# A change to a kernel

A Trainium2 kernel in raw Bass. Each change is traced through the code before it is run; then its result is given, and at the end why.

## The inputs

From the reference program:

~~~python
kernel_name = 'mk_adaln_d1_jaxref_r8_2fb08e'
~~~

The reference program's inputs, by name, type and shape:

~~~text
L0_attn_x: float32 [8, 1024, 128]
L0_attn_enc_q: float32 [8, 128, 16]
L0_attn_enc_v: float32 [8, 128, 16]
L0_attn_metric_w1: float32 [128, 64]
L0_attn_metric_b1: float32 [64]
L0_attn_metric_w2: float32 [64, 128]
L0_attn_metric_b2: float32 [128]
L0_attn_base_metric: float32 [8, 16]
L0_attn_hebb_U: float32 [8, 16, 4]
L0_attn_hebb_V: float32 [8, 4, 16]
L0_attn_decoder: float32 [128, 128]
L0_ffn_Wr: float32 [8, 128]
L0_ffn_A: float32 [8, 64, 128]
L0_ffn_Bw: float32 [8, 128, 64]
L0_c: float32 [8, 128]
L0_wmod: float32 [128, 768]
~~~

## The kernel

This version passes the check below. Parts that the changes do not touch are left out, as marked.

~~~python
from contextlib import ExitStack
import numpy as np
import concourse.bass as bass
from concourse import mybir
ALU = mybir.AluOpType
ACT = mybir.ActivationFunctionType
F32 = mybir.dt.float32
BF16 = mybir.dt.bfloat16
AX_X = mybir.AxisListType.X
P = 128
NB, T, D = 8, 1024, 128
NH, HD = 8, 16
WIN, TOPK = 64, 32
RANK = 4
NE, ER = 8, 64
NR, NG = 4, 2
TP = T + WIN
CH = P
NCH = NB * T // CH
CPB = T // CH
HALF = 512
VD = HD + 1
SW = 3 * WIN + 2 * HD
BIG = 1e30
GONE = -1e4
EPS_LN = 1e-5
GATE2 = 0.2 * 0.2
C_ID = 0
C_MASK = C_ID + P
C_UNF = C_MASK + SW
C_ROW = C_UNF + 2 * WIN
C_SELN = C_ROW + 3
C_SELQ = C_SELN + NG * NH
C_SELE = C_SELQ + NR * HD
C_BLK = C_SELE + HD
C_EXP = C_BLK + NG * NR
C_END = C_EXP + NE * ER
# ... lines 38 to 44 left out
    before = np.where(j > i, 0.0, BIG)
    none = np.zeros_like(own)
    first, middle, last = np.where(late, none, before), np.where(late, before, own), np.where(late, own, none)
# ... lines 48 to 65 left out
def adaln_block(nc, x, encq, encv, w1, b1, w2, b2, base, hebu, hebv, dec, wr, amat, bmat, cin, wmod, consts, out):
    ctx = ExitStack()
    def sb(name, shape, dt=F32):
        return ctx.enter_context(nc.sbuf_tensor(name, shape, dt))
    def sem(name):
        return ctx.enter_context(nc.semaphore(name))
    with ctx:
        con = sb("con", [P, C_END])
        encq_sb = sb("encq_sb", [P, NG, P])
        encv_sb = sb("encv_sb", [P, P])
# ... lines 76 to 85 left out
        b_sb = sb("b_sb", [P, 4, D])
# ... lines 87 to 89 left out
        ident = con[:, C_ID:C_ID + P]
# ... lines 91 to 98 left out
        g_b = sb("g_b", [P, NB, D])
# ... lines 100 to 127 left out
        mI = sb("mI", [P, 4, D])
        gate_er = sb("gate_er", [P, 4, NB])
        bsc = big[:].rearrange("p a s (b d) -> p (a s) b d", b=NB)
        hst = sb("hst", [P, 2, 3 * WIN])
        tst = sb("tst", [P, 2, NR, NG, CH])
        sst = sb("sst", [P, 2, NG, SW])
# ... lines 134 to 139 left out
        vst = sb("vst", [P, 4, NH, 2, VD])
# ... lines 141 to 156 left out
        x2 = sb("x2", [P, 2, D])
        st_c = sb("st_c", [P, 6])
        mv_c = sb("mv_c", [P, 2, 2])
        lv_c = sb("lv_c", [P, 1])
        rs_c = sb("rs_c", [P, 2])
        n_c = sb("n_c", [P, 2, D])
        h2T = sb("h2T", [P, 2, CH])
        yo = sb("yo", [P, 2, D])
        psD = ctx.enter_context(nc.psum_tensor("psD", [P, 4, 512], F32))
        psW = ctx.enter_context(nc.psum_tensor("psW", [P, 2, 512], F32))
        psC = ctx.enter_context(nc.psum_tensor("psC", [P, 512], F32))
        psX = ctx.enter_context(nc.psum_tensor("psX", [P, 512], F32))
        pH = psD[:].rearrange("p r (g x) -> p (r g) x", g=NG)
        pQH = pH[:, :, 3 * WIN:SW]
        pV = pH[:, :, SW:SW + 2 * HD]
        pC = psC[:, 0:NH * 2 * VD]
        pO = psX[:, 2 * P:3 * P]
        pAtt = psX[:, 3 * P:4 * P]
        pN2 = psX[:, 0:P]
        pY = psX[:, P:2 * P]
        pN = psW[0:NH, 0, 0:3 * WIN]
# ... lines 178 to 219 left out
        r0_dve = sem("r0_dve")
        r0_pe = sem("r0_pe")
        gb_free = sem("gb_free")
        bsc_ready = sem("bsc_ready")
        pG_ready = sem("pG_ready")
        gatew_ready = sem("gatew_ready")
        gb_ready = sem("gb_ready")
        ones_set = sem("ones_set")
        waits_alone = sem("waits_alone")
        opnd_ready = sem("opnd_ready")
        s_ready = sem("s_ready")
        pn_ready = sem("pn_ready")
        nst_ready = sem("nst_ready")
        rows_in = [sem("rows_in0"), sem("rows_in1")]
        dist_ready = sem("dist_ready")
        outer_ready = sem("outer_ready")
        d2_ready = sem("d2_ready")
        ln_done = sem("ln_done")
        key_ready = sem("key_ready")
        vst_ready = sem("vst_ready")
        qhs_ready = sem("qhs_ready")
        picked = sem("picked")
# ... lines 242 to 245 left out
        wts_ready = sem("wts_ready")
        c_ready = sem("c_ready")
# ... lines 248 to 265 left out
        rsc_ready = sem("rsc_ready")
        nc_ready = sem("nc_ready")
        pn2_ready = sem("pn2_ready")
# ... lines 269 to 272 left out
        def need(eng, s, value):
            if isinstance(value, int) and value <= 0:
                return
            eng.wait_ge(s, value)
        def wait_alone(eng, s, value):
            if isinstance(value, int) and value <= 0:
                return
            eng.wait_ge(s, value)
            if not isinstance(value, int):
                eng.sem_inc(waits_alone, 1)
        ROWS_IN = 16 * (1 + NR + NG + NR)
        FIRST, LAST = -3, NCH + 2
        LOOP0, LOOP1, UNROLL = 5, 58, 4
        def steps(eng, step, routing=None):
            for i in range(FIRST, LOOP0):
                if routing and i <= 1:
                    routing(i)
                step(i, i % UNROLL)
            with eng.Fori(LOOP0, LOOP1, UNROLL) as i0:
                for u in range(UNROLL):
                    step(i0 + u, (LOOP0 + u) % UNROLL)
            for i in range(LOOP1 + UNROLL - 1, LAST + 1):
                step(i, i % UNROLL)
        def there(i, off):
            return not isinstance(i, int) or 0 <= i + off < NCH
        def column(k):
            return k * CH + (k // CPB) * WIN
        block = ctx.enter_context(nc.Block())
        @block.sync
        def _(sync):
            xh = x.rearrange("(n c p) d -> p n c d", c=4, p=P)
            for n in range(2):
                sync.dma_start(xp[:, n], xh[:, n]).then_inc(xp_in[n], 16)
            sync.dma_start(c_sb[:], cin).then_inc(c_in, 16)
            sync.dma_start(wmod_sb[:], wmod).then_inc(c_in, 16)
            sync.dma_start(con[:], consts).then_inc(con_in, 16)
            sync.dma_start(encq_sb[:], encq).then_inc(wq_in, 16)
            for dst, src in ((encv_sb, encv), (w1_sb, w1), (b1_sb, b1), (w2_sb, w2), (b2_sb, b2), (base_sb, base),
                             (hebu_sb, hebu), (hebv_sb, hebv), (dec_sb, dec), (wr_sb, wr), (a_sb, amat), (b_sb, bmat)):
                sync.dma_start(dst[:], src).then_inc(wts_in, 16)
            sync.dma_start(x0_sb[:], x.rearrange("(b t) d -> b t d", b=NB)[:, 0, :]).then_inc(wts_in, 16)
            for n in range(2, 4):
                sync.dma_start(xp[:, n], xh[:, n]).then_inc(xp_in[n], 16)
            with sync.Fori(4, 2 * NB - 3, 4) as n0:
                for u in range(4):
                    sync.wait_ge(xn_ready, n0 - 3 + u)
                    sync.dma_start(xp[:, u], xh[:, bass.ds(n0 + u, 1)].squeeze(1)).then_inc(xp_in[u], 16)
            xc = x.rearrange("(n p) d -> p n d", p=P)
            oc = out.rearrange("(n p) d -> p n d", p=P)
            def step(i, ph):
                k = i - 3
                if there(i, -3):
                    s = (ph - 3) % 2
                    sync.wait_ge(yo_ready, k + 1)
                    sync.dma_start(oc[:, bass.ds(k, 1)].squeeze(1), yo[:, s]).then_inc(out_in[s], 16)
                k, s = i + 3, (ph + 3) % 2
                if there(i, 3):
                    c0 = column(k)
                    need(sync, dist_ready, k - 1)
                    sync.dma_start(hst[:, s], hT_all[:, bass.ds(c0, 3 * WIN)]).then_inc(rows_in[s], 16)
                    for r in range(NR):
                        rows = slice(32 * r, 32 * r + HD + 1)
                        sync.dma_start(tst[rows, s, r], qT_all[rows, :, bass.ds(c0 + WIN, CH)]).then_inc(rows_in[s], 16)
                    sync.wait_ge(nst_ready, k + 1)
                    for g in range(NG):
                        sync.dma_start(sst[HD:P:32, s, g, 0:3 * WIN], nst[g:NH:NG, s]).then_inc(rows_in[s], 16)
                    for r in range(NR):
                        sync.dma_start(tst[32 * r + HD + 1:32 * r + HD + 2, s, r], nst[NG * r:NG * (r + 1), s, WIN:3 * WIN]).then_inc(rows_in[s], 16)
                k = i + 1
                if there(i, 1):
                    need(sync, att_ready, k - 3)
                    sync.dma_start(xs[:, (ph + 1) % 4], xc[:, bass.ds(k, 1)].squeeze(1)).then_inc(xs_in[(ph + 1) % 4], 16)
            sync.wait_ge(pads_ready, 2 * NB)
            sync.wait_ge(q_ready, 4 * NB)
            sync.wait_ge(hT_ready, 2 * NB)
            sync.wait_ge(ones_set, 7)
            steps(sync, step)
            for s in range(2):
                sync.wait_ge(out_in[s], 16 * NCH // 2)
        @block.gpsimd
        def _(pool):
            links = [0]
            def link(ins):
                links[0] += 1
                ins.then_inc(pool_chain, 1)
                pool.wait_ge(pool_chain, links[0])
# ... lines 359 to 388 left out
            def step(i, ph):
                k, s, s4 = i - 2, ph % 2, (ph - 2) % 4
                if there(i, -2):
                    q, hb = qh[:, s4, :, 0:HD], qh[:, s4, :, HD:2 * HD]
                    h3 = "p (h e) -> p h e"
                    pool.wait_ge(rnn_ready, k + 1)
                    nc.gpsimd.tensor_tensor(hsc[:], gat[:, s], rnn[:, s], ALU.mult).then_inc(mix_step, 1)
                    pool.wait_ge(mix_step, 4 * k + 1)
                    nc.gpsimd.tensor_tensor(t2[:].rearrange(h3, h=NH), hb, hsc[:].unsqueeze(2).broadcast_to([P, NH, HD]),
                                            ALU.mult).then_inc(mix_step, 1)
                    pool.wait_ge(rden_ready, k + 1)
                    nc.gpsimd.tensor_tensor(t1[:].rearrange(h3, h=NH), cst[:, s, :, 0:HD],
                                            rden[:, s].unsqueeze(2).broadcast_to([P, NH, HD]), ALU.mult).then_inc(mix_step, 1)
                    pool.wait_ge(mix_step, 4 * k + 3)
                    nc.gpsimd.tensor_tensor(t1[:], t1[:], t2[:], ALU.add).then_inc(mix_step, 1)
                    pool.wait_ge(mix_step, 4 * k + 4)
                    need(pool, po_ready, k - 1)
                    nc.gpsimd.tensor_tensor(osp[:, s].rearrange(h3, h=NH), t1[:].rearrange(h3, h=NH), q,
                                            ALU.mult).then_inc(osp_ready, 1)
                k, s, s4 = i - 1, (ph - 1) % 2, (ph - 1) % 4
                if there(i, -1):
                    need(pool, wt_ready, 8 * (k - 1))
                    for w in range(2):
                        pool.wait_ge(wsel_ready, 2 * k + 1 + w)
                        heads = slice(4 * w, 4 * w + 4)
                        nc.gpsimd.tensor_tensor(
                            wun[:, s, heads].rearrange("p h (v j) -> p h v j", v=2),
                            work[:, s].rearrange("p (h j) -> p h j", h=NH)[:, heads].unsqueeze(2).broadcast_to([P, 4, 2, WIN]),
                            unf.unsqueeze(1).broadcast_to([P, 4, 2, WIN]), ALU.mult).then_inc(w_ready, 1)
                k, s = i - 1, (ph - 1) % 2
                if there(i, -1):
                    wait_alone(pool, n2_ready, k + 1)
                    nc.gpsimd.tensor_scalar(gat[:, s], n2[:, s], GATE2, 0.1, ALU.is_gt, ALU.mult).then_inc(n2g_ready, 1)
                    nc.gpsimd.tensor_scalar(n2g[:, s], n2[:, s], 1e-18, None, ALU.max).then_inc(n2g_ready, 1)
                k, s = i + 3, (ph + 3) % 2
                if there(i, 3):
                    b, c0 = k // CPB, column(k)
                    wait_alone(pool, dist_ready, k - 1)
                    win = qT_all[:, :, bass.ds(c0, 3 * WIN)]
                    nc.gpsimd.tensor_tensor(sst[:, s, :, 0:3 * WIN], win, aS[:, :, bass.ds(b, 1)].broadcast_to([P, NG, 3 * WIN]),
                                            ALU.mult).then_inc(s_ready, 1)
                    pool.wait_ge(s_ready, k + 1)
                    wait_alone(pool, pn_ready, k - 1)
                    nc.gpsimd.tensor_tensor(sqs[:, s], sst[:, s, :, 0:3 * WIN], win, ALU.mult).then_inc(opnd_ready, 1)
                k, s4 = i, ph % 4
                if there(i, 0):
                    pool.wait_ge(qhs_ready, k + 1)
                    need(pool, n2_ready, k)
                    nc.gpsimd.tensor_tensor(qsq[:].rearrange("p (h e) -> p h e", h=NH), qh[:, s4, :, 0:HD], qh[:, s4, :, 0:HD],
                                            ALU.mult).then_inc(qsq_ready, 1)
            def routing(i):
                if i == 1:
                    pool.wait_ge(gb_ready, 2)
            steps(pool, step, routing)
        @block.scalar
        def _(act):
            act.preload_act_table_set("natural_log_exp_and_others")
            act.wait_ge(c_in, 32)
            nc.scalar.activation(ec[:], c_sb[:], ACT.Exp, scale=-1.0).then_inc(ec_ready, 1)
            act.wait_ge(pmod_ready, 1)
            nc.scalar.activation(modT[:].rearrange("p j b -> p (j b)"), psC[:, 0:6 * NB], ACT.Copy).then_inc(modT_ready, 1)
            act.wait_ge(pmod_ready, 2)
            for j in range(2):
                nc.scalar.activation(modn[:, j * 384:(j + 1) * 384], psW[0:NB, j, 0:384], ACT.Copy).then_inc(modn_ready, 1)
            act.wait_ge(bias_set, 4)
            act.wait_ge(modT_ready, 2)
            act.wait_ge(con_in, 16)
            def invstd(n, u):
                act.wait_ge(mv_ready, 4 * n + 4)
                nc.scalar.activation(rs_p[:, u], mv_p[:, u, :, 1], ACT.Ln, bias=bias[:, 0:1]).then_inc(lnv_p, 1)
                act.wait_ge(lnv_p, n + 1)
                nc.scalar.activation(rs_p[:, u], rs_p[:, u], ACT.Exp, scale=-0.5).then_inc(rs_ready, 1)
            def columns(n):
                return bass.ds((n // 2) * TP + WIN + (n % 2) * HALF, HALF)
            def to_hT(n, u):
                b = n // 2
                act.wait_ge(pT_ready, n + 1)
                nc.scalar.activation(hT_all[:, columns(n)], psW[:, u % 2], ACT.Identity, bias=modT[:, 0, bass.ds(b, 1)],
                                     scale=modT[:, 1, bass.ds(b, 1)]).then_inc(hT_ready, 1)
            def to_q(n, u):
                for g in range(NG):
                    act.wait_ge(pq_ready, 2 * n + g + 1)
                    nc.scalar.activation(qT_all[:, g, columns(n)], psD[:, 2 * (u % 2) + g], ACT.Relu,
                                         bias=con[:, C_ROW + 2:C_ROW + 3],
                                         accum_out=qsum[:, g, u % 2, bass.ds(n // 2, 1)]).then_inc(q_ready, 1)
# ... lines 474 to 509 left out
            def routing(i):
                if i == -3:
                    act.wait_ge(r0_dve, 4)
                    nc.scalar.activation(s8[:, 7, 0:1], s8[:, 6, 1:2], ACT.Ln, bias=bias[0:NB, 0:1]).then_inc(r0_act, 1)
                    act.wait_ge(r0_act, 5)
                    nc.scalar.activation(s8[:, 7, 1:2], s8[:, 7, 0:1], ACT.Exp, scale=-0.5).then_inc(r0_act, 1)
                if i == -2:
                    act.wait_ge(r0_dve, 7)
                    nc.scalar.activation(s8[:, 11], s8[:, 8], ACT.Exp, bias=s8[:, 10, 0:1]).then_inc(r0_act, 1)
            def step(i, ph):
# ... lines 520 to 528 left out
                if there(i, 1):
                    act.wait_ge(dist_ready, k + 1)
                    need(act, picked, 16 * (k - 2) + 4)
                    e = key[:, s].rearrange("p (h j) -> p h j", h=NH)
                    nc.scalar.activation(e[0:WIN], pH[0:WIN, :, 0:WIN], ACT.Relu).then_inc(outer_ready, 1)
                if there(i, -2):
                    act.wait_ge(po_ready, i - 1)
                    nc.scalar.activation(oT[:, ph % 2], pO, ACT.Copy).then_inc(oT_ready, 1)
                if there(i, 1):
                    nc.scalar.activation(e[WIN:P], pH[WIN:P, :, 2 * WIN:3 * WIN], ACT.Relu).then_inc(outer_ready, 1)
                def to_wts(w):
                    if there(i, -1):
                        act.wait_ge(wt_ready, 8 * (i - 1) + 4 * w + 4)
                        need(act, c_ready, i - 2)
                        nc.scalar.activation(wts[:, (ph - 1) % 2, 4 * w:4 * w + 4].rearrange("p h t -> p (h t)"), psW[:, w],
                                             ACT.Copy).then_inc(wts_ready, 1)
                to_wts(0)
                if there(i, -2):
                    act.wait_ge(att_ready, i - 1)
                    nc.scalar.activation(x2[:, ph % 2], pAtt, ACT.Copy).then_inc(x2_ready, 1)
                k, s, s4 = i + 1, (ph + 1) % 2, (ph + 1) % 4
                if there(i, 1):
                    need(act, c_ready, k - 3)
                    nc.scalar.activation(vst[:, s4, :, :, 0:HD], pV.rearrange("p h (v e) -> p h v e", v=2),
                                         ACT.Relu).then_inc(vst_ready, 1)
                    need(act, osp_ready, k - 3)
                    nc.scalar.activation(qh[:, s4], pQH, ACT.Copy).then_inc(qhs_ready, 1)
                to_wts(1)
                k, s = i - 3, (ph - 3) % 2
                if there(i, -3):
                    b = k // CPB
                    act.wait_ge(pn2_ready, k + 1)
                    need(act, y_ready, k - 1)
                    nc.scalar.activation(h2T[:, s], pN2, ACT.Identity, bias=modT[:, 3, bass.ds(b, 1)],
# ... lines 563 to 575 left out
                if there(i, -1):
                    act.wait_ge(c_ready, k + 1)
                    need(act, osp_ready, k - 1)
                    pc = pC.rearrange("p (h v e) -> p h v e", h=NH, v=2)
# ... lines 580 to 586 left out
                if there(i, -2):
                    act.wait_ge(mvc_ready, k + 1)
                    nc.scalar.activation(lv_c[:], mv_c[:, s, 1:2], ACT.Ln, bias=bias[:, 0:1]).then_inc(lnc_done, 1)
                    act.wait_ge(lnc_done, k + 1)
                    nc.scalar.activation(rs_c[:, s:s + 1], lv_c[:], ACT.Exp, scale=-0.5).then_inc(rsc_ready, 1)
                k, s = i + 3, (ph + 3) % 2
                if there(i, 3):
                    act.wait_ge(pn_ready, k + 1)
                    need(act, rows_in[s], ROWS_IN * (k // 2))
                    nc.scalar.activation(nst[:, s], pN, ACT.Copy).then_inc(nst_ready, 1)
            steps(act, step, routing)
        @block.vector
        def _(dve):
            links = [0]
            def link(ins):
                links[0] += 1
                ins.then_inc(dve_chain, 1)
                dve.wait_ge(dve_chain, links[0])
# ... lines 605 to 624 left out
            def stats(n, u):
                dve.wait_ge(xp_in[u], 16 * (n // 4) + 16)
                for c in range(4):
                    v.bn_stats(st_p[:, u, c], xp[:, u, c]).then_inc(st_ready, 1)
                for c in range(4):
                    wait_alone(dve, st_ready, 4 * n + c + 1)
                    v.bn_aggr(mv_p[:, u, c], st_p[:, u, c]).then_inc(mv_ready, 1)
            def normalise(n, u):
                dve.wait_ge(rs_ready, n + 1)
                need(dve, pT_ready, n - 1)
                for c in range(4):
                    last = v.tensor_scalar(xn[:, u % 2, c], xp[:, u, c], mv_p[:, u, c, 0:1],
                                           rs_p[:, u, c:c + 1], ALU.subtract, ALU.mult)
                last.then_inc(xn_ready, 1)
            def every_8th(b):
                dve.wait_ge(q_ready, 4 * b + 4)
                v.tensor_reduce(qsum8[:, :, bass.ds(b, 1)], qT_all[:, :, bass.ds(b * TP + WIN, T // 8, step=8)],
                                AX_X, ALU.add).then_inc(qsum8_ready, 1)
            stats(0, 0)
            stats(1, 1)
            normalise(0, 0)
            stats(2, 2)
            normalise(1, 1)
            with dve.Fori(2, 2 * NB - 5, 4) as n0:
                for u in range(4):
                    n = n0 + u
                    stats(n + 1, (u + 3) % 4)
                    normalise(n, (u + 2) % 4)
                    if u % 2 == 1:
                        every_8th((n0 + u - 3) // 2)
            stats(2 * NB - 1, 3)
            normalise(2 * NB - 2, 2)
            normalise(2 * NB - 1, 3)
            every_8th(NB - 2)
            every_8th(NB - 1)
            link(v.tensor_tensor(sig[:], qsum[:, :, 0], qsum[:, :, 1], ALU.add))
            link(v.tensor_scalar(sig[:], sig[:], 1.0 / T, None, ALU.mult))
            dve.wait_ge(qsum8_ready, NB)
            v.scalar_tensor_tensor(out=sig[:], in0=qsum8[:], scalar=0.5 * 8 / T, in1=sig[:], op0=ALU.mult,
                                   op1=ALU.add).then_inc(sig_ready, 1)
            def gate_weights(pr):
                dve.wait_ge(pgate_ready, pr + 1)
                two = slice(2 * pr, 2 * pr + 2)
                gate_ps = psC[:].rearrange("p (b u d) -> p b u d", b=2, u=2)
                v.tensor_tensor(dec_b[:, two], dec_sb[:].unsqueeze(1).broadcast_to([P, 2, D]), gate_ps[:, :, 0], ALU.mult)
                v.tensor_copy(g_b[:, two], gate_ps[:, :, 1]).then_inc(gatew_ready, 1)
            dve.wait_ge(wts_in, 16 * 13)
            gate_weights(0)
# ... lines 673 to 676 left out
            link(v.tensor_reduce(s8[:, 0], z8[:, 3].rearrange(h3, h=NH), AX_X, ALU.add))
            v.tensor_scalar(s8[:, 1], s8[:, 0], 1e-18, None, ALU.max).then_inc(r0_dve, 1)
            link(v.tensor_scalar(s8[:, 4], s8[:, 0], GATE2, 0.1, ALU.is_gt, ALU.mult))
            gate_weights(1)
# ... lines 681 to 723 left out
            def routing(i):
                if i == -1:
                    dve.wait_ge(r0_pe, 4)
                    lg = s8[:, 8]
                    link(v.tensor_copy(lg, psX[0:NB, 144:144 + NE]))
                    link(v.max(s8[:, 9], lg))
                    v.tensor_scalar(s8[:, 10, 0:1], s8[:, 9, 0:1], -1.0, None, ALU.mult).then_inc(r0_dve, 1)
                    link(v.tensor_scalar(s8[:, 12], lg, s8[:, 9, 1:2], None, ALU.is_gt))
                    link(v.tensor_scalar(s8[:, 13], lg, s8[:, 9, 1:2], None, ALU.is_equal))
                    link(v.tensor_copy(s8[:, 14], s8[:, 13]))
                    for sh in (1, 2, 4):
                        link(v.tensor_copy(s8[:, 15], s8[:, 14]))
                        link(v.tensor_tensor(s8[:, 14, sh:NE], s8[:, 14, sh:NE], s8[:, 15, 0:NE - sh], ALU.add))
                    link(v.tensor_reduce(s8[:, 16, 0:1], s8[:, 12], AX_X, ALU.add))
                    link(v.tensor_scalar(s8[:, 16, 1:2], s8[:, 16, 0:1], -1.0, 2.0, ALU.mult, ALU.add))
                    link(v.tensor_scalar(s8[:, 17], s8[:, 14], s8[:, 16, 1:2], None, ALU.is_le))
                    link(v.tensor_tensor(s8[:, 17], s8[:, 17], s8[:, 13], ALU.mult))
                    link(v.tensor_tensor(s8[:, 17], s8[:, 17], s8[:, 12], ALU.add))
                    dve.wait_ge(r0_act, 7)
                    link(v.tensor_tensor(s8[:, 18], s8[:, 11], s8[:, 17], ALU.mult))
                    link(v.tensor_reduce(s8[:, 19, 0:1], s8[:, 18], AX_X, ALU.add))
                    link(v.reciprocal(s8[:, 19, 1:2], s8[:, 19, 0:1]))
                    v.tensor_scalar(s8[:, 20], s8[:, 18], s8[:, 19, 1:2], None, ALU.mult).then_inc(r0_dve, 1)
                    dve.wait_ge(r0_pe, 5)
                    v.tensor_copy(gateT[:], psX[0:NE, 152:152 + NB]).then_inc(r0_dve, 1)
                    dve.wait_ge(r0_pe, 6)
                    link(v.tensor_copy(gate_er[:].rearrange("p k b -> p (k b)"), psX[:, 160:160 + 4 * NB]))
                if i == 0:
                    for kt in range(4):
                        v.tensor_tensor(bsc[:, kt], b_sb[:, kt].unsqueeze(1).broadcast_to([P, NB, D]),
                                        gate_er[:, kt].unsqueeze(2).broadcast_to([P, NB, D]), ALU.mult).then_inc(bsc_ready, 1)
                if i == 1:
                    for half, bank in enumerate((psC, psX)):
                        four = slice(4 * half, 4 * half + 4)
                        dve.wait_ge(pG_ready, half + 1)
                        link(v.tensor_tensor(mI[:], bank[:].rearrange("p (b d) -> p b d", b=4),
                                             ident.unsqueeze(1).broadcast_to([P, 4, D]), ALU.add))
                        v.tensor_tensor(g_b[:, four], g_b[:, four], mI[:], ALU.mult).then_inc(gb_ready, 1)
                        if half == 0:
                            dve.wait_ge(gb_ready, 1)
            def rounds(i, ph, rnd, between=None, late=None):
                s = ph % 2
                src = key[:, s] if rnd == 0 else work[:, s]
                for half in range(2):
                    wait_alone(dve, picked, 16 * i + 4 * (rnd - 1) + 3 + half)
                    for h in range(4 * half, 4 * half + 4):
                        last = v.max(m8[:, h], src[:, h * WIN:(h + 1) * WIN])
                    last.then_inc(picked, 1)
                if between:
                    between()
                for half in range(2):
                    wait_alone(dve, picked, 16 * i + 4 * rnd + 1 + half)
                    if late and half == 1:
                        late()
                    for h in range(4 * half, 4 * half + 4):
                        cols = slice(h * WIN, (h + 1) * WIN)
                        last = v.match_replace(work[:, s, cols], m8[:, h], src[:, cols], GONE)
                    last.then_inc(picked, 1)
            def step(i, ph):
                if there(i, 0):
                    dve.wait_ge(key_ready, i + 1)
                    rounds(i, ph, 0, lambda: wait_alone(dve, w_ready, 2 * (i - 1)))
                k, s = i - 3, (ph - 3) % 2
                if there(i, -3):
                    dve.wait_ge(rsc_ready, k + 1)
                    need(dve, pn2_ready, k - 1)
                    v.tensor_scalar(n_c[:, s], x2[:, s], mv_c[:, s, 0:1], rs_c[:, s:s + 1], ALU.subtract,
                                    ALU.mult).then_inc(nc_ready, 1)
                k, s = i - 1, (ph - 1) % 2
                if there(i, -1):
                    dve.wait_ge(qsq_ready, k + 1)
                    need(dve, n2g_ready, 2 * (k - 1))
                    v.tensor_reduce(n2[:, s], qsq[:].rearrange("p (h e) -> p h e", h=NH), AX_X, ALU.add).then_inc(n2_ready, 1)
                if there(i, 0):
                    rounds(i, ph, 1)
                k, s = i + 1, (ph + 1) % 2
                if there(i, 1):
                    dve.wait_ge(qhs_ready, k + 1)
                    e = key[:, s].rearrange("p (h j) -> p h j", h=NH)
                    v.scalar_tensor_tensor(out=e, in0=pH[:, :, WIN:2 * WIN], scalar=0.0, in1=e, op0=ALU.max, op1=ALU.min).then_inc(d2_ready, 1)
                if there(i, 0):
                    rounds(i, ph, 2)
                if there(i, -2):
                    dve.wait_ge(x2_ready, i - 1)
                    v.bn_stats(st_c[:], x2[:, ph % 2]).then_inc(stc_ready, 1)
                def between():
                    if there(i, -2):
                        wait_alone(dve, stc_ready, i - 1)
                        v.bn_aggr(mv_c[:, ph % 2], st_c[:]).then_inc(mvc_ready, 1)
                    if there(i, -1):
                        s = (ph - 1) % 2
                        dve.wait_ge(cst_ready, 2 * i)
                        need(dve, rden_ready, i - 2)
                        v.tensor_scalar(den[:, s], cst[:, s, :, HD], 1e-8, None, ALU.add).then_inc(den_done, 1)
                def late():
                    if there(i, -1):
                        dve.wait_ge(den_done, i)
                        v.reciprocal(rden[:, (ph - 1) % 2], den[:, (ph - 1) % 2]).then_inc(rden_ready, 1)
                if there(i, 0):
                    rounds(i, ph, 3, between, late)
                else:
                    between()
                    late()
            steps(dve, step, routing)
        @block.tensor
        def _(pe):
# ... lines 830 to 846 left out
            def to_pT(n, u):
                pe.wait_ge(xn_ready, n + 1)
                need(pe, hT_ready, n - 1)
                for c in range(4):
                    last = nc.tensor.transpose(psW[:, u % 2, c * P:(c + 1) * P], xn[:, u % 2, c], ident)
                last.then_inc(pT_ready, 1)
            def to_pq(n, u):
                pe.wait_ge(hT_ready, n + 1)
                for g in range(NG):
                    mm(psD[:, 2 * (u % 2) + g], encq_sb[:, g],
                       hT_all[:, bass.ds((n // 2) * TP + WIN + (n % 2) * HALF, HALF)],
                       start=True, stop=True).then_inc(pq_ready, 1)
# ... lines 859 to 869 left out
            def gate_rows(pr):
                pe.wait_ge(gates_n_ready, 1)
                need(pe, gatew_ready, pr)
                for j in range(2):
                    last = mm(psC[:, j * 256:(j + 1) * 256], con[0:NB, 2 * pr + j:2 * pr + j + 1].broadcast_to([NB, P]),
                              gn[:].rearrange("b u d -> b (u d)"), start=True, stop=True)
                last.then_inc(pgate_ready, 1)
# ... lines 877 to 885 left out
            for g in range(NG):
                o = psW[0:NB, 1, 0:256].rearrange("p (a r g e) -> p a r g e", a=2, r=NR, g=NG)[:, :, :, g]
                mm(o, qT_all[:, g, first], selheb[:, g].rearrange("p a (r e) -> p a r e", r=NR), start=True, stop=True)
            mm(psW[0:NB, 1, 256:384], hT_all[:, first], encv_sb[:], start=True, stop=True).then_inc(p0_ready, 1)
            pe.wait_ge(h1_ready, 1)
            for g in range(NG):
# ... lines 892 to 894 left out
            pe.wait_ge(z_ready, 1)
            pe.wait_ge(r0_dve, 2)
            nc.tensor.transpose(psX[:, 128:128 + NB], z8[:, 6], con[0:NB, 0:NB]).then_inc(r0_pe, 1)
            gate_rows(2)
            pe.wait_ge(r0_dve, 3)
            mm(psX[0:NB, 256:384], o0T[:], dec_sb[:], start=True, stop=True).then_inc(r0_pe, 1)
            gate_rows(3)
            pe.wait_ge(r0_dve, 5)
            nc.tensor.transpose(psX[:, 136:136 + NB], z8[:, 8], con[0:NB, 0:NB]).then_inc(r0_pe, 1)
            pe.wait_ge(bf_set, 2)
            pe.wait_ge(ones_set, 7)
            def routing(i):
                if i == -2:
                    pe.wait_ge(r0_dve, 6)
                    mm(psX[0:NB, 144:144 + NE], h0T[:], wr_sb[:], start=True, stop=True).then_inc(r0_pe, 1)
                    pe.wait_ge(r0_dve, 8)
                    nc.tensor.transpose(psX[0:NE, 152:152 + NB], s8[:, 20], con[0:NB, 0:NB]).then_inc(r0_pe, 1)
                    pe.wait_ge(r0_dve, 9)
                    for kt in range(4):
                        last = mm(psX[:, 160 + kt * NB:160 + (kt + 1) * NB], con[0:NE, C_EXP + kt * P:C_EXP + (kt + 1) * P],
                                  gateT[:], start=True, stop=True)
                    last.then_inc(r0_pe, 1)
                if i == 1:
                    pe.wait_ge(bsc_ready, 4)
                    pe.wait_ge(gatew_ready, NB // 2)
                    for half, bank in enumerate((psC, psX)):
                        for kt in range(4):
                            last = mm(bank[:], a_sb[:, kt], bsc[:, kt, 4 * half:4 * half + 4].rearrange("p b d -> p (b d)"),
                                      start=(kt == 0), stop=(kt == 3))
                        last.then_inc(pG_ready, 1)
                    pe.wait_ge(gb_ready, 2)
            def bank_of(r):
                return psD[:, r].rearrange("p (g x) -> p g x", g=NG)
            def distances(s, r):
                mm(bank_of(r)[:, :, 0:SW], ident_bf[:], mask_bf[:].unsqueeze(1).broadcast_to([P, NG, SW]), start=True,
                   stop=False, skip_group_check=True)
                for g in range(NG):
                    mm(bank_of(r)[:, g, 0:SW], tst[:, s, r, g], sst[:, s, g], start=False, stop=(g == NG - 1),
                       skip_group_check=True)
            def step(i, ph):
                s = ph % 2
                if there(i, -2):
                    pe.wait_ge(osp_ready, i - 1)
                    need(pe, yo_ready, i - 3)
                    nc.tensor.transpose(pO, osp[:, s], ident).then_inc(po_ready, 1)
                def weights_T(w):
                    k, s = i - 1, (ph - 1) % 2
                    if there(i, -1):
                        pe.wait_ge(w_ready, 2 * k + 1 + w)
                        if w == 0:
                            need(pe, nst_ready, min(k + 4, NCH) if isinstance(k, int) else k + 4)
                        need(pe, wts_ready, 2 * k - 1 + w)
                        for h in range(4 * w, 4 * w + 4):
                            nc.tensor.transpose(psW[:, w, (h % 4) * P:(h % 4 + 1) * P], wun[:, s, h],
                                                ident).then_inc(wt_ready, 1)
                weights_T(0)
                s, x4 = ph % 2, (ph - 2) % 4
                if there(i, -2):
                    k = i - 2
                    pe.wait_ge(xs_in[x4], 16 * (k // 4) + 16)
                    pe.wait_ge(oT_ready, k + 1)
                    mm(pAtt, ident, xs[:, x4], start=True, stop=False)
                    mm(pAtt, oT[:, s], dec_b[:, bass.ds(k // CPB, 1)].squeeze(1), start=False, stop=True).then_inc(att_ready, 1)
                weights_T(1)
                k, s = i - 3, (ph - 3) % 2
                if there(i, -3):
                    pe.wait_ge(nc_ready, k + 1)
                    need(pe, x2_ready, min(k + 2, NCH) if isinstance(k, int) else k + 2)
                    nc.tensor.transpose(pN2, n_c[:, s], ident).then_inc(pn2_ready, 1)
                k, s, s4 = i - 1, (ph - 1) % 2, (ph - 1) % 4
                if there(i, -1):
                    need(pe, cst_ready, 2 * k)
                    pe.wait_ge(vst_ready, k + 1)
                    for h in range(NH):
                        if h % 4 == 0:
                            pe.wait_ge(wts_ready, 2 * k + 1 + h // 4)
                        last = mm(pC[:, h * 2 * VD:(h + 1) * 2 * VD], wts[:, s, h],
                                  vst[:, s4, h].rearrange("p v e -> p (v e)"), start=True, stop=True)
                    last.then_inc(c_ready, 1)
                k, s = i - 3, (ph - 3) % 2
                if there(i, -3):
                    pe.wait_ge(h2T_ready, k + 1)
                    mm(pY, ident, x2[:, s], start=True, stop=False)
                    mm(pY, h2T[:, s], g_b[:, bass.ds(k // CPB, 1)].squeeze(1), start=False, stop=True).then_inc(y_ready, 1)
                k, s = i + 3, (ph + 3) % 2
                if there(i, 3):
# ... lines 981 to 983 left out
                    for g in range(NG):
                        last = mm(pN, seln[:, g], sqs[:, s, g], start=(g == 0), stop=(g == NG - 1))
                    last.then_inc(pn_ready, 1)
                k, s = i + 2, (ph + 2) % 2
                if there(i, 2):
                    pe.wait_ge(rows_in[s], ROWS_IN * (k // 2) + ROWS_IN)
                    need(pe, d2_ready, k)
                    for r in range(NR):
                        distances(s, r)
                    for v in range(2):
                        for r in range(NR):
                            last = mm(bank_of(r)[:, :, SW + v * HD:SW + (v + 1) * HD], hst[:, s, v * WIN:(v + 2) * WIN],
                                      encv_sb[:, r * NG * HD:(r + 1) * NG * HD].rearrange("p (g e) -> p g e", g=NG),
                                      start=True, stop=True)
                    last.then_inc(dist_ready, 1)
            steps(pe, step, routing)
def kernel(**inputs):
    import concourse.bacc as bacc
    from concourse.bass_utils import run_bass_kernel_spmd
    a = {k.replace("L0_", ""): np.asarray(v) for k, v in inputs.items()}
    def padded(w):
        w = w.reshape(w.shape[:-1] + (NR, NG, HD))
        w = np.moveaxis(w, -2, -3)
        w = np.pad(w, [(0, 0)] * (w.ndim - 1) + [(0, 32 - HD)])
        return w.reshape(w.shape[:-3] + (NG, P))
    encq = a["attn_enc_q"].transpose(1, 0, 2).reshape(D, P)
    arrays = {
        "x": a["attn_x"].reshape(NB * T, D),
        "encq": padded(encq),
        "encv": a["attn_enc_v"].transpose(0, 2, 1).reshape(P, D).T,
        "w1": padded(a["attn_metric_w1"].T).transpose(2, 1, 0),
        "b1": a["attn_metric_b1"].reshape(64, 1),
        "w2": padded(a["attn_metric_w2"]),
        "b2": padded(a["attn_metric_b2"]).T,
        "base": padded(a["attn_base_metric"].reshape(P)).T,
        "hebu": a["attn_hebb_U"].transpose(0, 2, 1).reshape(NH * RANK, HD),
        "hebv": a["attn_hebb_V"].reshape(NH * RANK, HD),
        "dec": a["attn_decoder"],
        "wr": a["ffn_Wr"].T,
        "amat": a["ffn_A"].reshape(4, P, D).transpose(1, 0, 2),
        "bmat": a["ffn_Bw"].transpose(0, 2, 1).reshape(4, P, D).transpose(1, 0, 2),
        "cin": a["c"].T,
        "wmod": a["wmod"],
        "consts": constants(),
    }
    nc = bacc.Bacc("TRN2", target_bir_lowering=False, num_devices=1)
    arrays = {f"in_{k}": np.ascontiguousarray(v) for k, v in arrays.items()}
    args = [nc.dram_tensor(k, v.shape, F32, kind="ExternalInput").ap() for k, v in arrays.items()]
    args.append(nc.dram_tensor("out_0", (NB * T, D), F32, kind="ExternalOutput").ap())
    adaln_block(nc, *args)
    r = run_bass_kernel_spmd(nc, [arrays], core_ids=[0])
    return r.results[0]["out_0"].reshape(NB, T, D)
~~~

## The check

Each version is built for the chip and then run in the instruction-level simulator with its race detector on. The run must end, and the outputs must be finite and agree with the reference within bounds. A version can fail by a data race, a semaphore race, a deadlock, NaN or inf, wrong values, a read of memory that it has not written, or a refusal by the build. The simulator fills memory that was never written with NaN and refuses most reads of bytes that still belong to an earlier tile.

## Change 1, to the kernel above

~~~diff
--- before.py
+++ after.py
@@ -168,7 +168,7 @@
         psX = ctx.enter_context(nc.psum_tensor("psX", [P, 512], F32))
         pH = psD[:].rearrange("p r (g x) -> p (r g) x", g=NG)
         pQH = pH[:, :, 3 * WIN:SW]
-        pV = pH[:, :, SW:SW + 2 * HD]
+        pV = psW[:, 1, 0:2 * P].rearrange("p (v x) -> p v x", v=2)
         pC = psC[:, 0:NH * 2 * VD]
         pO = psX[:, 2 * P:3 * P]
         pAtt = psX[:, 3 * P:4 * P]
@@ -232,6 +232,7 @@
         nst_ready = sem("nst_ready")
         rows_in = [sem("rows_in0"), sem("rows_in1")]
         dist_ready = sem("dist_ready")
+        v_ready = sem("v_ready")
         outer_ready = sem("outer_ready")
         d2_ready = sem("d2_ready")
         ln_done = sem("ln_done")
@@ -415,6 +416,12 @@
                             wun[:, s, heads].rearrange("p h (v j) -> p h v j", v=2),
                             work[:, s].rearrange("p (h j) -> p h j", h=NH)[:, heads].unsqueeze(2).broadcast_to([P, 4, 2, WIN]),
                             unf.unsqueeze(1).broadcast_to([P, 4, 2, WIN]), ALU.mult).then_inc(w_ready, 1)
+                k, s = i - 3, (ph - 3) % 2
+                if there(i, -3):
+                    wait_alone(pool, pn2_ready, k - 1)
+                    wait_alone(pool, rsc_ready, k + 1)
+                    nc.gpsimd.tensor_scalar(n_c[:, s], x2[:, s], mv_c[:, s, 0:1], rs_c[:, s:s + 1], ALU.subtract,
+                                            ALU.mult).then_inc(nc_ready, 1)
                 k, s = i - 1, (ph - 1) % 2
                 if there(i, -1):
                     wait_alone(pool, n2_ready, k + 1)
@@ -437,8 +444,13 @@
                     nc.gpsimd.tensor_tensor(qsq[:].rearrange("p (h e) -> p h e", h=NH), qh[:, s4, :, 0:HD], qh[:, s4, :, 0:HD],
                                             ALU.mult).then_inc(qsq_ready, 1)
             def routing(i):
+                if i == 0:
+                    pool.wait_ge(r0_dve, 10)
+                    for kt in range(2, 4):
+                        nc.gpsimd.tensor_tensor(bsc[:, kt], b_sb[:, kt].unsqueeze(1).broadcast_to([P, NB, D]),
+                                                gate_er[:, kt].unsqueeze(2).broadcast_to([P, NB, D]), ALU.mult).then_inc(bsc_ready, 1)
                 if i == 1:
-                    pool.wait_ge(gb_ready, 2)
+                    pool.wait_ge(pG_ready, 2)
             steps(pool, step, routing)
         @block.scalar
         def _(act):
@@ -548,9 +560,6 @@
                     nc.scalar.activation(x2[:, ph % 2], pAtt, ACT.Copy).then_inc(x2_ready, 1)
                 k, s, s4 = i + 1, (ph + 1) % 2, (ph + 1) % 4
                 if there(i, 1):
-                    need(act, c_ready, k - 3)
-                    nc.scalar.activation(vst[:, s4, :, :, 0:HD], pV.rearrange("p h (v e) -> p h v e", v=2),
-                                         ACT.Relu).then_inc(vst_ready, 1)
                     need(act, osp_ready, k - 3)
                     nc.scalar.activation(qh[:, s4], pQH, ACT.Copy).then_inc(qhs_ready, 1)
                 to_wts(1)
@@ -594,6 +603,12 @@
                     act.wait_ge(pn_ready, k + 1)
                     need(act, rows_in[s], ROWS_IN * (k // 2))
                     nc.scalar.activation(nst[:, s], pN, ACT.Copy).then_inc(nst_ready, 1)
+                k, s4 = i + 2, (ph + 2) % 4
+                if there(i, 2):
+                    act.wait_ge(v_ready, k + 1)
+                    need(act, c_ready, k - 3)
+                    nc.scalar.activation(vst[:, s4, :, :, 0:HD], pV.rearrange("p v (h e) -> p h v e", h=NH),
+                                         ACT.Relu).then_inc(vst_ready, 1)
             steps(act, step, routing)
         @block.vector
         def _(dve):
@@ -645,18 +660,24 @@
             normalise(0, 0)
             stats(2, 2)
             normalise(1, 1)
-            with dve.Fori(2, 2 * NB - 5, 4) as n0:
+            for n in range(2, 4):
+                stats(n + 1, (n + 1) % 4)
+                normalise(n, n)
+            with dve.Fori(4, 2 * NB - 7, 4) as n0:
                 for u in range(4):
                     n = n0 + u
-                    stats(n + 1, (u + 3) % 4)
-                    normalise(n, (u + 2) % 4)
-                    if u % 2 == 1:
-                        every_8th((n0 + u - 3) // 2)
+                    stats(n + 1, (u + 1) % 4)
+                    normalise(n, u)
+                    if u % 2 == 0:
+                        every_8th((n0 - 4 + u) // 2)
+            for n in range(2 * NB - 4, 2 * NB - 2):
+                stats(n + 1, (n + 1) % 4)
+                normalise(n, n % 4)
             stats(2 * NB - 1, 3)
             normalise(2 * NB - 2, 2)
             normalise(2 * NB - 1, 3)
-            every_8th(NB - 2)
-            every_8th(NB - 1)
+            for b in range(NB - 4, NB):
+                every_8th(b)
             link(v.tensor_tensor(sig[:], qsum[:, :, 0], qsum[:, :, 1], ALU.add))
             link(v.tensor_scalar(sig[:], sig[:], 1.0 / T, None, ALU.mult))
             dve.wait_ge(qsum8_ready, NB)
@@ -747,20 +768,20 @@
                     dve.wait_ge(r0_pe, 5)
                     v.tensor_copy(gateT[:], psX[0:NE, 152:152 + NB]).then_inc(r0_dve, 1)
                     dve.wait_ge(r0_pe, 6)
-                    link(v.tensor_copy(gate_er[:].rearrange("p k b -> p (k b)"), psX[:, 160:160 + 4 * NB]))
-                if i == 0:
-                    for kt in range(4):
+                    v.tensor_copy(gate_er[:].rearrange("p k b -> p (k b)"), psX[:, 160:160 + 4 * NB]).then_inc(r0_dve, 1)
+                    dve.wait_ge(r0_dve, 10)
+                    for kt in range(2):
                         v.tensor_tensor(bsc[:, kt], b_sb[:, kt].unsqueeze(1).broadcast_to([P, NB, D]),
                                         gate_er[:, kt].unsqueeze(2).broadcast_to([P, NB, D]), ALU.mult).then_inc(bsc_ready, 1)
                 if i == 1:
-                    for half, bank in enumerate((psC, psX)):
-                        four = slice(4 * half, 4 * half + 4)
-                        dve.wait_ge(pG_ready, half + 1)
-                        link(v.tensor_tensor(mI[:], bank[:].rearrange("p (b d) -> p b d", b=4),
-                                             ident.unsqueeze(1).broadcast_to([P, 4, D]), ALU.add))
-                        v.tensor_tensor(g_b[:, four], g_b[:, four], mI[:], ALU.mult).then_inc(gb_ready, 1)
-                        if half == 0:
-                            dve.wait_ge(gb_ready, 1)
+                    expert_matrices(0)
+            def expert_matrices(half):
+                four = slice(4 * half, 4 * half + 4)
+                dve.wait_ge(pG_ready, half + 1)
+                need(dve, gb_ready, half)
+                link(v.tensor_tensor(mI[:], (psC, psX)[half][:].rearrange("p (b d) -> p b d", b=4),
+                                     ident.unsqueeze(1).broadcast_to([P, 4, D]), ALU.add))
+                v.tensor_tensor(g_b[:, four], g_b[:, four], mI[:], ALU.mult).then_inc(gb_ready, 1)
             def rounds(i, ph, rnd, between=None, late=None):
                 s = ph % 2
                 src = key[:, s] if rnd == 0 else work[:, s]
@@ -783,12 +804,8 @@
                 if there(i, 0):
                     dve.wait_ge(key_ready, i + 1)
                     rounds(i, ph, 0, lambda: wait_alone(dve, w_ready, 2 * (i - 1)))
-                k, s = i - 3, (ph - 3) % 2
-                if there(i, -3):
-                    dve.wait_ge(rsc_ready, k + 1)
-                    need(dve, pn2_ready, k - 1)
-                    v.tensor_scalar(n_c[:, s], x2[:, s], mv_c[:, s, 0:1], rs_c[:, s:s + 1], ALU.subtract,
-                                    ALU.mult).then_inc(nc_ready, 1)
+                    if isinstance(i, int) and i == 1:
+                        expert_matrices(1)
                 k, s = i - 1, (ph - 1) % 2
                 if there(i, -1):
                     dve.wait_ge(qsq_ready, k + 1)
@@ -809,6 +826,7 @@
                 def between():
                     if there(i, -2):
                         wait_alone(dve, stc_ready, i - 1)
+                        wait_alone(dve, nc_ready, i - 3)
                         v.bn_aggr(mv_c[:, ph % 2], st_c[:]).then_inc(mvc_ready, 1)
                     if there(i, -1):
                         s = (ph - 1) % 2
@@ -907,6 +925,7 @@
                 if i == -2:
                     pe.wait_ge(r0_dve, 6)
                     mm(psX[0:NB, 144:144 + NE], h0T[:], wr_sb[:], start=True, stop=True).then_inc(r0_pe, 1)
+                if i == -1:
                     pe.wait_ge(r0_dve, 8)
                     nc.tensor.transpose(psX[0:NE, 152:152 + NB], s8[:, 20], con[0:NB, 0:NB]).then_inc(r0_pe, 1)
                     pe.wait_ge(r0_dve, 9)
@@ -914,7 +933,7 @@
                         last = mm(psX[:, 160 + kt * NB:160 + (kt + 1) * NB], con[0:NE, C_EXP + kt * P:C_EXP + (kt + 1) * P],
                                   gateT[:], start=True, stop=True)
                     last.then_inc(r0_pe, 1)
-                if i == 1:
+                if i == 0:
                     pe.wait_ge(bsc_ready, 4)
                     pe.wait_ge(gatew_ready, NB // 2)
                     for half, bank in enumerate((psC, psX)):
@@ -922,15 +941,15 @@
                             last = mm(bank[:], a_sb[:, kt], bsc[:, kt, 4 * half:4 * half + 4].rearrange("p b d -> p (b d)"),
                                       start=(kt == 0), stop=(kt == 3))
                         last.then_inc(pG_ready, 1)
-                    pe.wait_ge(gb_ready, 2)
             def bank_of(r):
                 return psD[:, r].rearrange("p (g x) -> p g x", g=NG)
             def distances(s, r):
                 mm(bank_of(r)[:, :, 0:SW], ident_bf[:], mask_bf[:].unsqueeze(1).broadcast_to([P, NG, SW]), start=True,
                    stop=False, skip_group_check=True)
                 for g in range(NG):
-                    mm(bank_of(r)[:, g, 0:SW], tst[:, s, r, g], sst[:, s, g], start=False, stop=(g == NG - 1),
-                       skip_group_check=True)
+                    last = mm(bank_of(r)[:, g, 0:SW], tst[:, s, r, g], sst[:, s, g], start=False, stop=(g == NG - 1),
+                              skip_group_check=True)
+                return last
             def step(i, ph):
                 s = ph % 2
                 if there(i, -2):
@@ -944,6 +963,8 @@
                         if w == 0:
                             need(pe, nst_ready, min(k + 4, NCH) if isinstance(k, int) else k + 4)
                         need(pe, wts_ready, 2 * k - 1 + w)
+                        if w == 1:
+                            need(pe, vst_ready, min(k + 3, NCH) if isinstance(k, int) else k + 3)
                         for h in range(4 * w, 4 * w + 4):
                             nc.tensor.transpose(psW[:, w, (h % 4) * P:(h % 4 + 1) * P], wun[:, s, h],
                                                 ident).then_inc(wt_ready, 1)
@@ -963,6 +984,8 @@
                     nc.tensor.transpose(pN2, n_c[:, s], ident).then_inc(pn2_ready, 1)
                 k, s, s4 = i - 1, (ph - 1) % 2, (ph - 1) % 4
                 if there(i, -1):
+                    if isinstance(i, int) and i == 1:
+                        pe.wait_ge(gb_ready, 2)
                     need(pe, cst_ready, 2 * k)
                     pe.wait_ge(vst_ready, k + 1)
                     for h in range(NH):
@@ -987,14 +1010,13 @@
                 k, s = i + 2, (ph + 2) % 2
                 if there(i, 2):
                     pe.wait_ge(rows_in[s], ROWS_IN * (k // 2) + ROWS_IN)
+                    need(pe, wts_ready, 2 * (k - 2))
+                    for v in range(2):
+                        last = mm(pV[:, v], hst[:, s, v * WIN:(v + 2) * WIN], encv_sb[:], start=True, stop=True)
+                    last.then_inc(v_ready, 1)
                     need(pe, d2_ready, k)
                     for r in range(NR):
-                        distances(s, r)
-                    for v in range(2):
-                        for r in range(NR):
-                            last = mm(bank_of(r)[:, :, SW + v * HD:SW + (v + 1) * HD], hst[:, s, v * WIN:(v + 2) * WIN],
-                                      encv_sb[:, r * NG * HD:(r + 1) * NG * HD].rearrange("p (g e) -> p g e", g=NG),
-                                      start=True, stop=True)
+                        last = distances(s, r)
                     last.then_inc(dist_ready, 1)
             steps(pe, step, routing)
 def kernel(**inputs):
~~~

### Trace

1. Hunks in the diff's order.
   - `pV` moves from psD columns SW onward to `psW[:, 1, 0:2 * P]`.
   - A new semaphore `v_ready` appears.
   - Pool gains the `n_c` op, and `routing(0)` for `bsc[:, 2:4]`. Its wait at i == 1 becomes `pG_ready` 2.
   - Act's `vst` copy moves to the end of the step, for k = i+2 instead of i+1.
   - The vector prologue loop is reshaped. `gate_er` increments `r0_dve`, two `bsc` slices move to i == -1, and `expert_matrices` is split over i == 1.
   - The vector `n_c` op is removed, and `between` gains an `nc_ready` wait.
   - PE `routing` is spread over -2, -1 and 0.
   - `weights_T(1)` gains a `vst_ready` wait, and C at i == 1 gains `gb_ready` 2.
   - V matmuls come before the distances, with a `wts_ready` wait. `dist_ready` rides on the last distance matmul.

2. V operands. `mm(pV[:, v], hst[...128 columns], encv_sb[:])` writes 128 fp32 columns twice, all in bank 1 of psW (256 of 512). Head order was (r g) and stays h = 2r+g. The Act view `p v (h e) -> p h v e` matches `vst[:, s4, :, :, 0:HD]`. This is legal and correct in value.

3. Vector prologue. n = 2, 3 are peeled. `Fori(4, 9, 4)` runs n0 = 4 and 8, so n = 4..11 with slot u = n % 4. `every_8th` gets b = 0, 1 then 2, 3. Then n = 12, 13, 14, 15 follow, and b = 4..7. Eight calls in all meet `qsum8_ready` NB.

4. Routing counts. `r0_dve` goes to 7 at s8 row 10, 8 at row 20, 9 at `gateT` and 10 at `gate_er`. PE at -2 gives `r0_pe` 4, and at -1 waits 8 and 9 and gives 5 and 6. Act at -2 waits 7, and the vector queue supplies it from its routing(-1), which needs only `r0_pe` 4. No cycle. `bsc_ready` gets 2 from vector and 2 from Pool, and PE waits 4 in routing(0).

5. Is the G product safe with less waiting? Pool writes `wun` only after `pG_ready` 2, when PE has read all of `bsc`. The declaration of `big` is left out, so which buffers alias it is not guessed. PE writes psC in C(0) only after `gb_ready` 2, and psX in `pO` at step 2, later on the same queue. Vector gives `gb_ready` 2 in step 1 after round 0, which needs `key_ready` 2 and no C(0). `mI` reuse is held by `need(dve, gb_ready, 1)`. Closed.

6. Pool `n_c`, chunk k = i-3. It waits `rsc_ready` k+1 (so `mv_c`, `x2` and `rs_c` are written) and `pn2_ready` k-1 (slot reuse). `mv_c` is overwritten at vector step i for chunk i-2, the slot of chunk i-4. The wait `nc_ready` i-3 covers chunk i-4. `rs_c` is rewritten for the same slot after Act's `pn2_ready` k+1 with k = i-3, which follows `n_c` of chunk i-3. `x2` is rewritten after `att_ready`, behind the pY matmul of chunk i-4, which depends on `pn2` and so on `n_c`. All operands are in SBUF, legal for Pool.

7. Steady state of bank 1, middle trip i = 20. PE transposes chunk 19 into bank 1 after `vst_ready` 22, so V(21) has been read. V(22) then waits `wts_ready` 2 * 20 = 40, so Act has read both halves of chunk 19. At its end Act step 20 waits `v_ready` 23 and reads V(22). `c_ready` k-3 = 19 guards the slot of `vst`. The order holds with no cycle: V(22) needs nothing of Act step 20 behind `to_wts(1)` and the `h2T` of pY, which precede. Last: i = 61 writes V(63), and i = 62 has `min(64, 64)`; later steps also use 64.

8. Does anything hold V(k) behind Act's read of V(k-1) before the first `weights_T(1)`? That wait sits under `if there(i, -1)`, so it first runs at i = 1. V(0), V(1) and V(2) are written at i = -2, -1 and 0. Their own wait is `need(pe, wts_ready, 2 * (k - 2))`, with values -4, -2 and 0, all skipped by `value <= 0`.

9. V(1) against the read of V(0). Act step -2 ends: `nst` of chunk 1 (`nst_ready` 2), then `v_ready` 1, then the `vst` copy of V(0) (`vst_ready` 1). PE step -1 waits before V(1):
   - `rows_in[1]`, from sync, which depends on `nst_ready` 2. That increment is on the instruction before the `vst` copy, so it says nothing about the copy.
   - `r0_dve` 8 and 9 in routing(-1). These depend on `r0_act` 7, issued in Act routing(-2), before Act step -2.
   - the pN operands of chunk 2 (`opnd_ready`). Pool step -1 needs `dist_ready` 1 and `pn_ready` 1, from PE alone.
   
   Three PE lines (981-983) ahead of pN are left out and unchanged. Of the visible Act increments, `nst_ready` 3 comes only after `pn_ready` 3, the pN product itself. `qhs_ready` first reaches PE through `d2_ready` 1, and `need(pe, d2_ready, k)` stands after the V matmuls. A `vst_ready` wait in the left-out lines is unlikely, as V did not use this bank before.

10. V(2) against the read of V(1). Act reads V(1) as the last item of step -1. PE step 0 has passed `d2_ready` 1, which covers Act only through `qh` of chunk 0, earlier in Act step -1. `nst_ready` 3, reached through `rows_in[0]`, is also earlier than the copy. `bsc_ready` 4 comes from vector and Pool, and depends on nothing from Act's end of step -1. Again nothing orders the two.

11. Kind of conflict. PE writes and Act reads psW bank 1, columns 0 to 255, all partitions. The Trainium skill's PSUM page says two engines on one bank and quadrant must be kept apart by a semaphore, as the hardware does not arbitrate. PE probably arrives late in practice, having waited for the routing chain in both cases, so values may come out right. That is timing, not order.

12. Other places. In the old layout the V matmuls shared psD and stood behind `d2_ready` k, which implied Act's `qhs` and the `vst` copy before it. The move dropped that protection for V, and the replacement begins only at i = 1. `hst` reuse still waits `dist_ready`, which follows V on PE's in-order matmuls. `psD` reads by Act and vector are still covered through `d2_ready`.

13. Weighing. Deadlock, counts, values and legality close. The remaining fault is the start-up overwrite of `pV` in steps -1 and 0 with no semaphore path from Act's copy. A race detector that works from the ordering should report it at V(1). One that notices only real overlap might let it through, as the surrounding waits leave much slack. The forecast is a data race on psW bank 1.

Verdict before the run: it fails with a data race (chance of passing: 24 in 100).

### Result

The version failed with a data race.

~~~text
PsumBankConflict: PSUM bank conflict (core 0): PE WRITE(psW) and the earlier Activation READ(psW) both use PSUM bank 5, partitions 0-31, and nothing orders them: the earlier instruction is Activation instruction #102 and engine PE is only synchronized with Activation instructions through #101.
Prior Instruction I-1481 : ACT Activation wait:S[v_ready]>=1 out=[dt.float32@vst_set:[[1088, 128], [17, 16], [1, 16]]] in=[dt.float32@psW_set+512:[[1024, 128], [16, 8], [128, 2], [1, 16]], 0, 1, 0] func=ActivationFunctionType.Relu  update:S[vst_ready]++1
Current Instruction I-4444 :  PE Matmult wait:S[rows_in1]>=176 out=[dt.float32@psW_set+512:[[1024, 128], [1, 128]]] in=[dt.float32@encv_sb_set:[[128, 128], [1, 128]], dt.float32@hst_set+192:[[384, 128], [1, 128]]] start_tensor_calc=True stop_tensor_calc=True tile_size=(128, 128) tile_position=(0, 0) 
~~~

## Trying a fix

Steps 8 to 10 found it. V(1) writes psW bank 1 (PSUM bank 5) after `rows_in1` 176, while Act's read of V(0) increments `vst_ready` to 1, which PE has not awaited. The repair makes each V(k) wait for `vst_ready` k, including k = 2.

~~~diff
--- before.py
+++ after.py
@@ -1012,4 +1012,5 @@
                     pe.wait_ge(rows_in[s], ROWS_IN * (k // 2) + ROWS_IN)
                     need(pe, wts_ready, 2 * (k - 2))
+                    need(pe, vst_ready, k)
                     for v in range(2):
                         last = mm(pV[:, v], hst[:, s, v * WIN:(v + 2) * WIN], encv_sb[:], start=True, stop=True)
~~~

V(k) now follows Act's copy of V(k-1). From i = 1 the value i+2 is what `weights_T(1)` already awaited, so only steps -1 and 0 gain an order. There Act's end of the preceding step needs only `pn_ready` and `v_ready` from that step's PE work, and the routing chain starts from `r0_pe` 4, so no cycle appears. The risk is a later race, in the routing or Pool moves, that the first report hid. Chance of passing: 86 in 100.

The patched version passed the check.

The run confirms that `need(pe, vst_ready, k)` removes the reported conflict, and no other fault showed; the patched version was not run on a chip. The patch cures the fault. It gives up PE's freedom to write V(1) and V(2) ahead of Activation's preceding copy, and keeps the rest of the change. The forecast's "needs only `pn_ready` and `v_ready`" rests partly on left-out Activation lines. No further place to mend shows.

## Why change 1 failed

The deciding rule is on the Trainium skill's PSUM page: the chip does not arbitrate a bank and quadrant shared by two engines, so a semaphore must keep them apart. In the passing kernel, V lay in psD behind `need(pe, d2_ready, k)`. That count followed `qhs_ready`, whose increment came after the `vst` copy in Activation's queue. A chip is exposed too, though timing may hide it.

The trace in hindsight. The forecast was right. Step 9 decided it, with step 8 supplying the skipped waits; both hold.

The result settles step 13's doubt whether the detector needs real overlap: it reports missing order. Step 10's pair, V(2) against the read of V(1), is not named by the message, but follows from the code, and the patched version orders it as well. No run tested that pair alone.

Step 9 rested partly on the left-out lines before pN, which the message settles for V(1). Step 5 left the unseen declaration of `big` open. That PE "probably arrives late in practice" was a guess that no run measured.

To carry over. When a PSUM operand moves to another bank and its product is issued ahead of an old wait, list what that wait implied, then evaluate each replacement wait for the first chunks, where `need` skips values of zero or less and `there` skips whole blocks.
